# A change to a kernel

A Trainium2 kernel in raw Bass. Each change is traced through the code before it is run; then its result is given, and at the end why.

## The inputs

The reference program's inputs, by name, type and shape:

~~~text
x: float32 [3125, 256]
src: int32 [50000]
dst: int32 [50000]
edge_weight: float32 [50000]
L0_gnn_W_self: float32 [256, 256]
L0_gnn_W_neigh: float32 [256, 256]
L0_gnn_bias: float32 [256]
L0_ffn_ln_w: float32 [256]
L0_ffn_ln_b: float32 [256]
L0_ffn_W: float32 [256, 256]
L0_ffn_b: float32 [256]
~~~

## The kernel

This version passes the check below. Parts that the changes do not touch are left out, as marked.

~~~python
from contextlib import ExitStack
import concourse.bass as bass
from concourse import mybir
F32 = mybir.dt.float32
F16 = mybir.dt.float16
I32 = mybir.dt.int32
ALU = mybir.AluOpType
ACT = mybir.ActivationFunctionType
AX_X = mybir.AxisListType.X
def gnn_ffn_kernel(nc, x, src, dst, edge_weight, w_self, w_neigh, gnn_bias, ln_w, ln_b, w_ffn, b_ffn, out):
    N, C = x.shape
    E = src.shape[0]
    STEPS = 30
    LN_EPS = 1e-5
# ... lines 15 to 42 stand in the diff
        def sem(name):
# ... lines 44 to 59 stand in the diff
        rows_s = sb("rows_s", [128, 2, EG])
        src_i = sb("src_i", [128, 2, EG], I32)
        tab_cols = sb("tab_cols", [128, 4])
        tab_max = sb("tab_max", [128, 2])
        tab_int = sb("tab_int", [128, 2], I32)
        tab = sb("tab", [1, GROUPS, 2], I32)
        dstT = sb("dstT", [128, GROUPS + 1, 2])
        wT = sb("wT", [128, GROUPS + 1, 2])
        srcT = sb("srcT", [128, GROUPS * 2 + RING], I32)
        idx = sb("idx", [128, RING], I32)
        onehot = sb("onehot", [128, 2, 2, W])
# ... lines 71 to 77 stand in the diff
        wT_all = sb("wT_all", [128, 4, KC, C])
        w16 = sb("w16", [128, 2, KC, C], F16)
        rowsum = sb("rowsum", [128, 3, KC])
        rowmean = sb("rowmean", [128, 3, KC])
        lnw_bc = sb("lnw_bc", [128, C])
# ... lines 83 to 88 stand in the diff
        rstd = sb("rstd", [P, NT])
        ssq = sb("ssq", [P, NT])
        sd = sb("sd", [P, NT])
        var = sb("var", [P, NT])
        shift = sb("shift", [P, NT])
# ... lines 94 to 103 stand in the diff
        s_x = [sem(f"x_loaded_{g}") for g in range(NG)]
        s_par = sem("parameters_loaded")
        s_ident = sem("ident_made")
        s_cst = sem("constants_made")
        s_touch = sem("touch_made")
# ... lines 109 to 116 left out
        s_ln1w = sem("ln1_in_dram")
        s_wTt = sem("weights_transposed")
        s_wTe = sem("weights_evicted")
        s_fold = sem("weights_folded")
        s_bff = sem("ffn_bias_product")
# ... lines 122 to 125 left out
        s_selfe = sem("self_summed")
# ... lines 127 to 132 left out
        s_pad = sem("padding_made")
# ... lines 134 to 136 left out
        s_rw = sem("weight_sums_inverted")
# ... lines 138 to 141 left out
        s_np = sem("neigh_product")
        s_gsum = sem("gnn_row_summed")
        s_ss = sem("row_squares_summed")
        s_var = sem("x_variance_ready")
# ... lines 146 to 207 stand in the diff
            rest = table[RQ * EG:(GROUPS - 1) * EG].rearrange("(r k) -> r k", k=EG)
            eng.dma_start(tile[0:RQ - 1, 1, :], rest).then_inc(s, 16)
            tail = table[(GROUPS - 1) * EG:E].rearrange("(a k) -> a k", a=1)
            eng.dma_start(tile[RQ - 1:RQ, 1, 0:LAST], tail).then_inc(s, 16)
        def fill_edges(eng, table, tile, s):
            fill = table[E - (EG - LAST):E].rearrange("(a k) -> a k", a=1)
            eng.dma_start(tile[RQ - 1:RQ, 1, LAST:EG], fill).then_inc(s, 16)
# ... lines 215 to 221 stand in the diff
                sp.dma_start(w_raw[:, m, :, :], w.rearrange("(k p) c -> p k c", p=128)).then_inc(s_par, 16)
            sp.dma_start(lnw_bc[:], ln_w.rearrange("(a c) -> a c", a=1).broadcast_to([128, C])).then_inc(s_par, 16)
# ... lines 224 to 239 stand in the diff
            nc.gpsimd.memset(ident[:], 0.0).then_inc(s_pool, 1)
            pool.wait_ge(s_pool, 1)
            nc.gpsimd.affine_select(out=ident[:], in_=ident[:], compare_op=ALU.not_equal, fill=1.0, base=0,
                                    pattern=[[-1, 128]], channel_multiplier=1).then_inc(s_ident, 1)
            nc.gpsimd.memset(neighT[:, :, C:C + 1], 1.0 / (SHIFT * C)).then_inc(s_cst, 1)
            nc.gpsimd.iota(iota_f[:], pattern=[[1, SPAN]], base=0, channel_multiplier=0,
# ... lines 246 to 257 left out
            def layer_step(g):
                if g < NG:
                    pool.wait_ge(s_ss, (g + 1) * GT)
                    nc.gpsimd.tensor_scalar(ssq[:, rows_of(g)], ssq[:, rows_of(g)], EPS_NORM ** 2, None, ALU.max).then_inc(s_pool, 1)
                    pool.wait_ge(s_pool, g + 2)
                    nc.gpsimd.tensor_tensor(norm[:, rows_of(g)], ssq[:, rows_of(g)], mhalf[:, :], ALU.pow).then_inc(s_norm, 1)
                if 1 <= g <= NG:
# ... lines 265 to 291 stand in the diff
            fill_edges(act, src, src_i, s_src)
            act.wait_ge(s_dve, 1)
            load_edges(act, edge_weight, rows_w, s_wts)
            def deviation(g):
                act.wait_ge(s_var, g + 1)
                nc.scalar.activation(sd[:, rows_of(g)], var[:, rows_of(g)], ACT.Sqrt).then_inc(s_sd, 1)
            deviation(0)
            for g in range(NG - 1):
                deviation(g + 1)
                act.wait_ge(s_rec, 3 * g + 3)
                for t in range(g * GT, (g + 1) * GT):
                    nc.scalar.activation(work[:, t, :], x_sb[:, t, :], ACT.Identity, bias=shift[:, t:t + 1],
                                         scale=rstd[:, t:t + 1]).then_inc(s_ln1, 1)
# ... lines 305 to 320 left out
            def first_rows(g):
                act.wait_ge(s_shift, g + 1)
                for t in range(g * GT, (g + 1) * GT):
                    ins = nc.scalar.activation(y_sb[:, t, :], x_sb[:, t, :], ACT.Identity, bias=shift[:, t:t + 1],
                                               scale=rstd[:, t:t + 1])
                ins.then_inc(s_first, 1)
            def layer_step(g):
                if g < NG:
# ... lines 329 to 365 stand in the diff
            nc.vector.memset(wT[:, GROUPS, :], 0.0).then_inc(s_pad, 1)
            nc.vector.memset(tab_max[:], 0.0).then_inc(s_xnum, 1)
            def group_tables():
# ... lines 369 to 375 left out
                for q in range(2):
                    nc.vector.tensor_scalar(rows_d[0:RQ, q, :], rows_d[0:RQ, q, :], tab_cols[0:RQ, q:q + 1], None,
                                            ALU.subtract).then_inc(s_tabE, 1)
                dve.wait_ge(s_tabE, 6)
                nc.vector.tensor_scalar(small_i[0:RQ, 0, 0:2], tab_int[0:RQ, :], W_SHIFT, None,
                                        ALU.arith_shift_right).then_inc(s_tabE, 1)
                dve.wait_ge(s_tabE, 7)
# ... lines 383 to 389 stand in the diff
                for t in tiles:
                    nc.vector.bn_aggr(mv[:, t, :], st[:, t, :]).then_inc(s_stat0, 1)
                dve.wait_ge(s_stat0, (g + 1) * 2 * GT)
                nc.vector.tensor_scalar(var[:, rows_of(g)], mv[:, rows_of(g), 1], LN_EPS, None, ALU.add).then_inc(s_var, 1)
            def x_factors(g):
                rows = rows_of(g)
# ... lines 396 to 424 left out
            nc.vector.tensor_copy(dstT[:, 0:GROUPS, :].rearrange("p g h -> p h g"),
                                  psA[:, 1, 0:per].rearrange("p (h g) -> p h g", h=2)).then_inc(s_tabE, 1)
            dve.wait_ge(s_tabT, 2)
            nc.vector.tensor_copy(tab[:, :, :].rearrange("p g a -> p a g"), psB[0:1, 0, 0:2 * GROUPS].rearrange("p (a g) -> p a g", a=2)).then_inc(s_tabE, 1)
            dve.wait_ge(s_tabT, 3)
# ... lines 430 to 436 stand in the diff
            dve.wait_ge(s_fold, KC + 1)
            nc.vector.tensor_reduce(rowsum[:, 2, :], w_fold[:, :, :], AX_X, ALU.add).then_inc(s_fold, 1)
            dve.wait_ge(s_fold, KC + 2)
            nc.vector.tensor_scalar(rowmean[:, :, :], rowsum[:, :, :], 1.0 / C, None, ALU.mult).then_inc(s_fold, 1)
            dve.wait_ge(s_fold, KC + 3)
            for m in range(2):
                for k in range(KC):
# ... lines 444 to 450 stand in the diff
            dve.wait_ge(s_wTe, 4)
# ... lines 452 to 462 stand in the diff
            entry = [dve.alloc_register(f"vector_entry_{n}") for n in range(2 * RG)]
            dve.reg_mov(extra, 0)
            def make_onehot(o, g, k, s):
                for h in range(2):
                    nc.vector.tensor_scalar(o[:, h, :], iota_f[:, 0:W] if k is None else iota_f[:, bass.ds(k * W, W)],
                                            dstT[:, bass.ds(g, 1), h], wT[:, bass.ds(g, 1), h],
                                            ALU.is_equal, ALU.mult).then_inc(s, 1)
            def add_window(at, slot, s):
                cols = numT[:, :, bass.ds(at, W)]
                nc.vector.tensor_tensor(cols, cols, psB[:, slot, 0:KC * W].rearrange("p (c w) -> p c w", w=W),
                                        ALU.add).then_inc(s, 1)
            def self_sum(t, u):
# ... lines 475 to 481 stand in the diff
                with dve.Fori(first, end) as i:
                    dve.load(entry, tab[0:1, bass.ds(i * RG, RG), :].rearrange("a g b -> a (g b)"))
                    for j in range(RG):
                        g = i * RG + j
# ... lines 486 to 502 left out
                        if j % 2:
                            a = (j // 2) * SEG
                            nc.vector.tensor_copy(idx[:, a:a + SEG],
                                                  srcT[:, bass.ds((i + 1) * RING + a, SEG)]).then_inc(s_idx, 1)
                        if j in SUM_AT[0:tiles]:
                            self_sum(i * 2 + SUM_AT.index(j), SUM_AT.index(j))
# ... lines 509 to 524 stand in the diff
                    nc.vector.scalar_tensor_tensor(out=x_sb[:, t, :], in0=y_sb[:, t, :], scalar=norm[:, t:t + 1],
                                                   in1=x_sb[:, t, :], op0=ALU.mult, op1=ALU.add).then_inc(s_sum, 1)
                for t in range(g * GT, (g + 1) * GT):
                    dve.wait_ge(s_sum, 3 * g * GT + t % GT + 1)
                    nc.vector.bn_stats(st[:, t, :], x_sb[:, t, :]).then_inc(s_sum, 1)
                for t in range(g * GT, (g + 1) * GT):
                    dve.wait_ge(s_sum, (3 * g + 1) * GT + t % GT + 1)
# ... lines 532 to 535 left out
            def first_shift(g):
                dve.wait_ge(s_rstd1, g + 1)
                nc.vector.scalar_tensor_tensor(out=shift[:, rows_of(g)], in0=mv[:, rows_of(g), 0], scalar=-1.0,
                                               in1=rstd[:, rows_of(g)], op0=ALU.mult, op1=ALU.mult).then_inc(s_shift, 1)
            dve.wait_ge(s_selfe, NT + 2)
            def layer_step(g):
                if g < NG:
                    weight_sums(g)
                    layer_sum(g)
                if g >= LEAD:
# ... lines 546 to 616 stand in the diff
                return nc.tensor.transpose(o, i, ident[0:n, 0:n])
            pe.wait_ge(s_ident, 1)
            def transpose_table(o, table):
                for h in range(2):
                    for q in range(2):
                        at = h * GROUPS + q * RQ
                        mm = transpose(o[:, at:at + RQ], table[0:RQ, q, h * 128:(h + 1) * 128], RQ)
                return mm
            pe.wait_ge(s_idxE, 2)
            transpose_table(psA[:, 0, :], rows_s).then_inc(s_idxT, 1)
            pe.wait_ge(s_tabE, 8)
            transpose_table(psA[:, 1, :], rows_d).then_inc(s_tabT, 1)
            for c in range(4):
                mm = transpose(psB[0:1, 0, c * RQ:(c + 1) * RQ], tab_cols[0:RQ, c:c + 1], RQ)
# ... lines 631 to 637 stand in the diff
                if m >= 2:
                    pe.wait_ge(s_wTe, m - 1)
                for ki in range(KC):
                    for ko in range(KC):
                        w = w_raw[:, m, ko, ki * 128:(ki + 1) * 128] if m < 3 else w_fold[:, ko, ki * 128:(ki + 1) * 128]
                        mm = transpose(psB[:, m % 2, ki * C + ko * 128:ki * C + (ko + 1) * 128], w, 128)
                mm.then_inc(s_wTt, 1)
            pe.wait_ge(s_wTe, 4)
# ... lines 646 to 652 stand in the diff
            pe.reg_mov(extra, 0)
            def window(j, s):
                for c in range(KC):
                    for h in range(2):
                        rows = gath[:, 2 * j + h, c * 128:(c + 1) * 128]
                        mm = nc.tensor.matmul(psB[:, j % 2, c * W:(c + 1) * W], rows, onehot[:, j % 2, h, :],
                                              start=(h == 0), stop=(h == 1))
                mm.then_inc(s, 1)
            def self_transposes(t, u):
                pe.wait_ge(s_row, t + 1)
                for k in range(KC):
                    mm = transpose(psA[:, u, k * P:(k + 1) * P], row_slot[:, u, k * 128:(k + 1) * 128], P)
                mm.then_inc(s_xT, 1)
            def self_product(t, u):
                pe.wait_ge(s_xTe, t + 1)
                pe.wait_ge(s_selfe, t + 1)
                for k in range(KC):
                    mm = nc.tensor.matmul(psB[0:P, 2 + u, 0:C], lnT[:, u, k, :], wT_all[:, 0, k, :],
# ... lines 671 to 673 left out
            for first, end, tiles in RUNS:
                with pe.Fori(first, end) as i:
                    pe.load(entry, tab[0:1, bass.ds(i * RG, RG), :].rearrange("a g b -> a (g b)"))
                    for j in range(RG):
# ... lines 678 to 683 left out
                        with pe.If(count > 1):
                            with pe.Fori(1, count) as k:
                                pe.wait_ge(s_xoh, pe.snap(extra, min_val=0, max_val=GROUPS * SPAN // W) * 2 + 2)
# ... lines 687 to 689 left out
                            self_transposes(i * 2 + TRANSPOSE_AT.index(j), TRANSPOSE_AT.index(j))
                        if j in PRODUCT_AT[0:tiles]:
# ... lines 692 to 734 stand in the diff
    import numpy as _np
    import concourse.bacc as _bacc
# ... lines 737 to 748 left out
~~~

## The check

Each version is built for the chip and then run in the instruction-level simulator with its race detector on. The run must end, and the outputs must be finite and agree with the reference within bounds. A version can fail by a data race, a semaphore race, a deadlock, NaN or inf, wrong values, a read of memory that it has not written, or a refusal by the build. The simulator fills memory that was never written with NaN and refuses most reads of bytes that still belong to an earlier tile.

## Change 1, to the kernel above

~~~diff
--- before.py
+++ after.py
@@ -15,28 +15,31 @@
     EPS_WSUM = 1e-8
     EPS_NORM = 1e-12
     Y_SCALE = 100.0
-    P = 125
-    NT = N // P
-    PT = 128
+    P = 112
+    NT = -(-N // P)
     KC = C // 128
-    GT = 5
+    GT = 4
     NG = NT // GT
+    B = GT * P
+    FULL = (NT - 1) * P
+    TAIL = N - FULL
+    TAIL_A = 96
     W = 64
     W_SHIFT = 6
     EG = 256
     RQ = 98
     GROUPS = 2 * RQ
     LAST = E - (GROUPS - 1) * EG
-    SPAN = NT * PT
+    SPAN = 3200
     SHIFT = 0.25
     RING = 28
     RG = RING // 2
     SEG = 4
     SEGS = RING // SEG
     BODIES = GROUPS // RG
-    assert GT == 5 and SPAN >= N + W and N == NT * P and NT == NG * GT and C == 256 and 0 < LAST <= EG and E >= EG
-    assert NT * KC * P <= RING * C and GROUPS % RG == 0 and RING % SEG == 0 and 1 << W_SHIFT == W
-    ln1_dram = nc.dram_tensor("ln1_scratch", [N, C], F32, kind="Internal").ap()
+    assert GT == 4 and NG == 7 and SPAN >= N + W and SPAN >= NT * P and NT == NG * GT and C == 256 and 0 < LAST <= EG
+    assert GROUPS % RG == 0 and RING % SEG == 0 and 1 << W_SHIFT == W and TAIL_A < TAIL <= P and NT == 2 * BODIES
+    ln1_dram = nc.dram_tensor("ln1_scratch", [NT * P, C], F32, kind="Internal").ap()
     with ExitStack() as ctx:
         def sb(name, shape, dt=F32):
             return ctx.enter_context(nc.sbuf_tensor(name, shape, dt))
@@ -44,16 +47,22 @@
             return ctx.enter_context(nc.semaphore(name))
         x_sb = sb("x_sb", [P, NT, C])
         y_sb = sb("y_sb", [P, NT, C])
-        work = sb("work", [P, NT, C])
+        work_all = sb("work", [128, NT, C])
+        work = work_all[0:P, :, :]
         gath = sb("gath", [128, RING, C])
-        hT = gath[:, :, :].rearrange("p r c -> p (r c)").bitcast(F16)[:, 0:NT * KC * 2 * PT].rearrange(
-            "p (t k s n) -> p t k s n", t=NT, k=KC, s=2)[:, :, :, :, 0:P]
         row_slot = sb("row_slot", [P, 2, C])
         lnT = sb("lnT", [128, 2, KC, P])
         numT = sb("numT", [128, KC, SPAN])
-        h16 = numT[0:P, :, :].rearrange("p a c -> p (a c)").bitcast(F16)[:, 0:NT * 2 * C].rearrange(
-            "p (s t c) -> p s t c", t=NT, s=2)
         iota_f = sb("iota_f", [128, SPAN])
+        gath_flat = gath[:, :, :].rearrange("p r c -> p (r c)")
+        uT = gath_flat[:, 0:2 * KC * B].rearrange("p (r k n) -> p r k n", r=2, k=KC)
+        sqT = gath_flat[:, 2 * KC * B:4 * KC * B].rearrange("p (r k n) -> p r k n", r=2, k=KC)
+        loT = gath_flat[:, 4 * KC * B:RING * C].bitcast(F16)[:, 0:NG * KC * B].rearrange(
+            "p (g k n) -> p g k n", g=NG, k=KC)
+        hiT = iota_f[:, :].bitcast(F16)[:, 0:NG * KC * B].rearrange("p (g k n) -> p g k n", g=NG, k=KC)
+        sT = numT[:, :, :].rearrange("p k n -> p (k n)")[:, 0:NG * KC * B].rearrange("p (g k n) -> p g k n", g=NG, k=KC)
+        hnT = work_all[:, :, :].rearrange("p t c -> p (t c)")[:, 0:NG * KC * B].rearrange(
+            "p (g k n) -> p g k n", g=NG, k=KC)
         small_i = sb("small_i", [128, 2, EG], I32)
         rows_w = sb("rows_w", [128, 2, EG])
         rows_d = sb("rows_d", [128, 2, EG])
@@ -71,7 +80,7 @@
         touch = sb("touch", [128, 1])
         touched = sb("touched", [128, 1])
         ident = sb("ident", [128, 128])
-        ident16 = sb("ident16", [128, 128], F16)
+        ones_c = sb("ones_c", [128, 2, 32])
         neighT = sb("neighT", [128, KC, C + 1])
         w_raw = sb("w_raw", [128, 3, KC, C])
         w_fold = sb("w_fold", [128, KC, C])
@@ -83,6 +92,14 @@
         bias_bc = sb("bias_bc", [P, C])
         bff_bc = sb("bff_bc", [P, C])
         lnb_col = sb("lnb_col", [128, KC])
+        bff_col = sb("bff_col", [128, KC])
+        bcol = sb("bcol", [128, KC])
+        b100 = sb("b100", [128, KC])
+        zero_col = sb("zero_col", [128, 1])
+        sums = sb("sums", [128, 2, P])
+        mean2 = sb("mean2", [P, 2, GT])
+        vstep = sb("vstep", [P, 2, GT])
+        rstep = sb("rstep", [P, 2, GT])
         lnb_mat = sb("lnb_mat", [128, KC, P])
         st = sb("st", [P, NT, 6])
         mv = sb("mv", [P, NT, 2])
@@ -94,10 +111,15 @@
         norm = sb("norm", [P, NT])
         wsum = sb("wsum", [P, NT])
         mhalf = sb("mhalf", [P, GT])
-        var_step = sb("var_step", [P, NG, 4, GT])
-        ZB = 5
-        psA = ctx.enter_context(nc.psum_tensor("psA", [128, 3, 512], F32))
-        psB = ctx.enter_context(nc.psum_tensor("psB", [128, ZB, 512], F32))
+        ZB = 4
+        ps = ctx.enter_context(nc.psum_tensor("ps", [128, 8, 512], F32))
+        psA = ps[:, 0:3, :]
+        psB = ps[:, 3:8, :]
+        psN = ps[:, 4:8, :]
+        psZ = ps[:, 0:4, :]
+        psF = ps[:, 4:6, :]
+        psS = ps[:, 6, :].rearrange("p (r n) -> p r n", r=2)
+        psV = ps[:, 7, :].rearrange("p (r n) -> p r n", r=2)
         s_dst = sem("dst_loaded")
         s_src = sem("src_loaded")
         s_wts = sem("edge_weights_loaded")
@@ -146,62 +168,66 @@
         s_sd = sem("deviation_ready")
         s_rec = sem("x_rstd_ready")
         s_first = sem("first_rows_ready")
-        s_y = sem("rows_ready")
-        s_tanh = sem("tanh_ready")
-        s_u = [sem(f"u_ready_{g}") for g in range(NG)]
+        s_w16 = sem("split_weights_ready")
+        s_xb = sem("bias_added_to_residual")
+        s_z = [sem(f"z_chunk_{c}_ready") for c in range(KC)]
+        s_tanh = [sem(f"tanh_chunk_{c}_ready") for c in range(KC)]
+        s_u = [sem(f"u_chunk_{c}_ready") for c in range(KC)]
         s_silu = sem("silu_ready")
-        s_w16 = sem("split_weights_ready")
-        s_hi = [sem(f"high_part_ready_{g}") for g in range(NG)]
+        s_sq = sem("squares_ready")
+        s_sum2 = sem("column_sums_ready")
+        s_sume = sem("column_sums_evicted")
+        s_sumT = sem("column_sums_transposed")
+        s_m2 = sem("squared_means_ready")
+        s_v = sem("variances_ready")
+        s_rs = sem("rstd_ready")
+        s_fac = sem("factors_spread")
+        s_hn = sem("normalized_ready")
+        s_hi = sem("high_part_ready")
         s_lo = sem("low_part_ready")
-        s_bn = sem("stats_ready")
-        s_rstd = sem("rstd_ready")
-        s_dev = sem("variance_chain")
-        s_vare = sem("variance_ready")
         s_pool = sem("pool_chain")
-        s_hT = sem("h_transposed")
-        s_hTe = sem("hT_evicted")
-        s_z = sem("ffn_product")
+        s_zr = sem("last_product_rows")
         s_res = sem("result_ready")
         s_out = sem("out_written")
         block = ctx.enter_context(nc.Block())
-        x_dram = x.rearrange("(t p) c -> p t c", p=P)
-        ln1_out = ln1_dram.rearrange("(t p) c -> p t c", p=P)
-        out_dram = out.rearrange("(t p) c -> p t c", p=P)
-        psT = psA[:, :, :].rearrange("p b c -> p (b c)").bitcast(F16).rearrange("p (m n) -> p m n", n=PT)
-        PAIRS = [(0, 2), (2, 4), (4, 5)]
-        NP = len(PAIRS)
-        HI_ON_ACT = (0, 2, 4)
-        U_ON_POOL = (2, 4)
+        K_LAST = (STEPS - 1) * NG
         K_END = STEPS * NG
+        UNROLL = 2 * NG
         FOLDED = KC + 3 + 4 * KC
         LEAD = 2
-        LAG = 4
         def rows_of(g):
             return slice(g * GT, (g + 1) * GT)
-        def z_bank(g, n):
-            return (g * NP + n) % ZB
-        def before(k, g, d, start, end):
-            if end and g - d >= 0:
-                return None
-            if start and g - d < 0:
-                return None
-            return k - d, (g - d) % NG
-        def ffn_slots(eng, slot, layer_step=None):
+        def move_rows(eng, dram, tile, g, s, store):
+            def move(d, t):
+                if store:
+                    eng.dma_start(d, t).then_inc(s, 16)
+                else:
+                    eng.dma_start(t, d).then_inc(s, 16)
+            full = dram[0:FULL, :].rearrange("(t p) c -> p t c", p=P)
+            if g < NG - 1:
+                move(full[:, rows_of(g), :], tile[:, rows_of(g), :])
+            else:
+                move(full[:, g * GT:NT - 1, :], tile[:, g * GT:NT - 1, :])
+                move(dram[FULL:FULL + TAIL_A, :], tile[0:TAIL_A, NT - 1, :])
+                move(dram[FULL + TAIL_A:N, :], tile[TAIL_A:TAIL, NT - 1, :])
+        def ffn_slots(slot, eng, layer_step=None):
             if layer_step:
-                for i in range(LEAD):
+                for i in range(NG + LEAD):
                     layer_step(i)
-            for g in range(NG):
-                if layer_step:
-                    layer_step(g + LEAD)
-                slot(g, g, True, False)
-            with eng.Fori(1, STEPS) as it:
-                for g in range(NG):
-                    slot(it * NG + g, g, False, False)
-            for g in range(LAG):
-                slot(K_END + g, g, False, True)
-        RUNS = [(0, NT // 2, 2), (NT // 2, NT // 2 + 1, 1), (NT // 2 + 1, BODIES, 0)]
+            for q in range(NG):
+                slot(q, q)
+            with eng.Fori(0, (STEPS - 2) // 2) as it:
+                for i in range(NG, NG + UNROLL):
+                    slot(it * UNROLL + i, i)
+            for q in range(K_LAST, K_END):
+                slot(q, q)
+        def lagged(q, d):
+            return not isinstance(q, int) or 0 <= q - d < K_LAST
+        def wait_block(eng, s, q, d):
+            if not isinstance(q, int) or q - d >= 0:
+                eng.wait_ge(s, q - d + 1 if isinstance(q, int) else q + (1 - d))
+        RUNS = [(0, BODIES, 2)]
         TRANSPOSE_AT, PRODUCT_AT, SUM_AT = (2, 9), (4, 11), (5, 12)
-        assert NT % 2 == 1 and BODIES > NT // 2 + 1
         def load_edges(eng, table, tile, s):
             full = table[0:RQ * EG].rearrange("(r k) -> r k", k=EG)
             eng.dma_start(tile[0:RQ, 0, :], full).then_inc(s, 16)
@@ -215,7 +241,9 @@
         @block.sync
         def _(sp):
             for g in range(NG):
-                sp.dma_start(x_sb[:, g * GT:(g + 1) * GT, :], x_dram[:, g * GT:(g + 1) * GT, :]).then_inc(s_x[g], 16)
+                if g == NG - 1:
+                    sp.wait_ge(s_touch, 2)
+                move_rows(sp, x, x_sb, g, s_x[g], False)
             load_edges(sp, dst, small_i, s_dst)
             fill_edges(sp, dst, small_i, s_dst)
             for m, w in enumerate((w_self, w_neigh, w_ffn)):
@@ -224,16 +252,18 @@
             sp.dma_start(bias_bc[:], gnn_bias.rearrange("(a c) -> a c", a=1).broadcast_to([P, C])).then_inc(s_par, 16)
             sp.dma_start(bff_bc[:], b_ffn.rearrange("(a c) -> a c", a=1).broadcast_to([P, C])).then_inc(s_par, 16)
             sp.dma_start(lnb_col[:], ln_b.rearrange("(k p) -> p k", p=128), allow_slow_non_contiguous=True).then_inc(s_par, 16)
+            sp.dma_start(bff_col[:], b_ffn.rearrange("(k p) -> p k", p=128), allow_slow_non_contiguous=True).then_inc(s_par, 16)
+            ln1_out = ln1_dram.rearrange("(t p) c -> p t c", p=P)
             for g in range(NG):
                 if g < NG - 1:
                     sp.wait_ge(s_ln1, (g + 1) * GT)
                 else:
                     sp.wait_ge(s_ln1v, GT)
-                sp.dma_start(ln1_out[:, g * GT:(g + 1) * GT, :], work[:, g * GT:(g + 1) * GT, :]).then_inc(s_ln1w, 16)
+                sp.dma_start(ln1_out[:, rows_of(g), :], work[:, rows_of(g), :]).then_inc(s_ln1w, 16)
             for g in range(NG):
-                sp.wait_ge(s_res, g + 1)
-                sp.dma_start(out_dram[:, g * GT:(g + 1) * GT, :], y_sb[:, g * GT:(g + 1) * GT, :]).then_inc(s_out, 16)
-            sp.wait_ge(s_out, 16 * NG)
+                sp.wait_ge(s_res, 2 * g + 2)
+                move_rows(sp, out, x_sb, g, s_out, True)
+            sp.wait_ge(s_out, 16 * (NG + 2))
             sp.wait_ge(s_ln1w, 16 * NG)
         @block.gpsimd
         def _(pool):
@@ -265,27 +295,27 @@
                     n = g - 1
                     pool.wait_ge(s_var, NG + n + 1)
                     nc.gpsimd.tensor_tensor(rstd[:, rows_of(n)], var[:, rows_of(n)], mhalf[:, :], ALU.pow).then_inc(s_rstd1, 1)
-            def low_part(k, g):
-                pool.wait_ge(s_hi[g], k + (NG - g))
-                nc.gpsimd.tensor_tensor(h16[:, 1, rows_of(g), :], work[:, rows_of(g), :], h16[:, 0, rows_of(g), :],
-                                        ALU.subtract).then_inc(s_lo, 1)
-            def sum_u(k, g):
-                if g in U_ON_POOL:
-                    pool.wait_ge(s_tanh, k + 1)
-                    nc.gpsimd.tensor_tensor(work[:, rows_of(g), :], work[:, rows_of(g), :], y_sb[:, rows_of(g), :],
-                                            ALU.add).then_inc(s_u[g], NG)
-            def rstd_of(k, g):
-                pool.wait_ge(s_vare, k + 1)
-                nc.gpsimd.tensor_tensor(rstd[:, rows_of(g)], var_step[:, g, 3, :], mhalf[:, :], ALU.pow).then_inc(s_rstd, 1)
-            def slot(k, g, start, end):
-                if not end:
-                    sum_u(k, g)
-                if b := before(k, g, 3, start, end):
-                    rstd_of(*b)
-                if b := before(k, g, 1, start, end):
-                    low_part(*b)
+            def bias_residual(g):
+                pool.wait_ge(s_first, g + 1)
+                nc.gpsimd.tensor_tensor(x_sb[:, rows_of(g), :], x_sb[:, rows_of(g), :],
+                                        bff_bc[:, :].unsqueeze(1).broadcast_to([P, GT, C]), ALU.add).then_inc(s_xb, 1)
+            def rstd_of(q, b, r):
+                wait_block(pool, s_v, q, b)
+                wait_block(pool, s_fac, q, b + 2)
+                nc.gpsimd.tensor_tensor(rstep[:, r, :], vstep[:, r, :], mhalf[:, :], ALU.pow).then_inc(s_rs, 1)
+            def low_part(q, b, g):
+                wait_block(pool, s_hn, q, b)
+                wait_block(pool, s_hi, q, b)
+                nc.gpsimd.tensor_tensor(loT[:, g, :, :], hnT[:, g, :, :], hiT[:, g, :, :], ALU.subtract).then_inc(s_lo, 1)
+            def slot(q, i):
+                if isinstance(q, int) and q < NG:
+                    bias_residual(q)
+                if lagged(q, 3):
+                    rstd_of(q, 3, (i - 3) % 2)
+                if lagged(q, 4):
+                    low_part(q, 4, (i - 4) % NG)
             pool.wait_ge(s_cst, 3)
-            ffn_slots(pool, slot, layer_step)
+            ffn_slots(slot, pool, layer_step)
         @block.scalar
         def _(act):
             load_edges(act, src, src_i, s_src)
@@ -329,37 +359,52 @@
                     squares(g)
                 if g >= LEAD:
                     first_rows(g - LEAD)
-            def evict(k, g):
-                act.wait_ge(s_hT, k + 1)
-                nc.scalar.copy(hT[:, rows_of(g), :, :, :].rearrange("p j k s n -> p (j k s) n"),
-                               psT[:, 0:GT * KC * 2, 0:P]).then_inc(s_hTe, 1)
-            def tanh_rows(k, g, start):
-                if start:
-                    act.wait_ge(s_first, g + 1)
-                else:
-                    act.wait_ge(s_y, (k - NG) * NP + (NP + ZB))
-                nc.scalar.activation(work[:, rows_of(g), :], y_sb[:, rows_of(g), :], ACT.Tanh, scale=1.0 / Y_SCALE).then_inc(s_tanh, 1)
-            def silu_rows(k, g):
-                act.wait_ge(s_u[g], k + (NG - g))
-                nc.scalar.activation(work[:, rows_of(g), :], work[:, rows_of(g), :], ACT.Silu, scale=1.0 / Y_SCALE).then_inc(s_silu, 1)
-            def high_part(k, g):
-                if g in HI_ON_ACT:
-                    act.wait_ge(s_silu, k + 1)
-                    act.wait_ge(s_np, NT)
-                    nc.scalar.copy(h16[:, 0, rows_of(g), :], work[:, rows_of(g), :]).then_inc(s_hi[g], NG)
-            def slot(k, g, start, end):
-                if not end:
-                    tanh_rows(k, g, start)
-                if b := before(k, g, 3, start, end):
-                    evict(*b)
-                if b := before(k, g, 1, start, end):
-                    silu_rows(*b)
-                if b := before(k, g, 1, start, end):
-                    high_part(*b)
-            ffn_slots(act, slot, layer_step)
+            def tanh_chunk(q, i, c):
+                wait_block(act, s_z[c], q, 0)
+                first = isinstance(q, int) and q < NG
+                nc.scalar.activation(uT[:, i % 2, c, :], psZ[:, (i % 2) * KC + c, 0:B], ACT.Tanh,
+                                     bias=zero_col[:, 0:1] if first else bcol[:, c:c + 1],
+                                     scale=1.0 / Y_SCALE).then_inc(s_tanh[c], 1)
+            def silu_rows(q, i):
+                for c in range(KC):
+                    wait_block(act, s_u[c], q, 0)
+                wait_block(act, s_hi, q, NG)
+                nc.scalar.activation(sT[:, i % NG, :, :], uT[:, i % 2, :, :], ACT.Silu, scale=1.0 / Y_SCALE).then_inc(s_silu, 1)
+            def square_rows(q, i):
+                wait_block(act, s_silu, q, 0)
+                wait_block(act, s_sum2, q, 2)
+                nc.scalar.activation(sqT[:, i % 2, :, :], sT[:, i % NG, :, :], ACT.Square).then_inc(s_sq, 1)
+            def evict_sums(q, b, r):
+                wait_block(act, s_sum2, q, b)
+                wait_block(act, s_sumT, q, b + 2)
+                nc.scalar.copy(sums[:, r, :], psS[:, r, 0:P]).then_inc(s_sume, 1)
+            def square_means(q, b, r):
+                wait_block(act, s_sumT, q, b)
+                wait_block(act, s_v, q, b + 2)
+                nc.scalar.activation(mean2[:, r, :], psV[0:P, r, 0:32 * GT].rearrange("p (j m) -> p j m", j=GT)[:, :, 0],
+                                     ACT.Square).then_inc(s_m2, 1)
+            def slot(q, i):
+                live = lagged(q, 0)
+                if live:
+                    tanh_chunk(q, i, 0)
+                    tanh_chunk(q, i, 1)
+                if lagged(q, 3):
+                    square_means(q, 3, (i - 3) % 2)
+                if lagged(q, 2):
+                    evict_sums(q, 2, (i - 2) % 2)
+                if live:
+                    silu_rows(q, i)
+                    square_rows(q, i)
+            ffn_slots(slot, act, layer_step)
         @block.vector
         def _(dve):
             nc.vector.memset(touch[:], 0.0).then_inc(s_touch, 1)
+            nc.vector.memset(x_sb[:, NT - 1, :], 0.0).then_inc(s_touch, 1)
+            nc.vector.memset(zero_col[:], 0.0).then_inc(s_pad, 1)
+            nc.vector.memset(ones_c[:], 0.0).then_inc(s_pad, 1)
+            dve.wait_ge(s_pad, 2)
+            nc.vector.memset(ones_c[:, 0, 0:16], 1.0 / C).then_inc(s_pad, 1)
+            nc.vector.memset(ones_c[:, 1, 16:32], 1.0 / C).then_inc(s_pad, 1)
             nc.vector.memset(rows_w[:], 0.0).then_inc(s_dve, 1)
             nc.vector.memset(srcT[:], 0).then_inc(s_idxE, 1)
             nc.vector.memset(dstT[:, GROUPS, :], 0.0).then_inc(s_pad, 1)
@@ -383,7 +428,7 @@
                 nc.vector.tensor_scalar(tab_cols[0:RQ, 2:4], small_i[0:RQ, 0, 0:2], 1.0, None, ALU.add).then_inc(s_tabE, 1)
             def x_stats(g):
                 tiles = range(g * GT, (g + 1) * GT)
-                dve.wait_ge(s_x[g], 16)
+                dve.wait_ge(s_x[g], 16 if g < NG - 1 else 48)
                 for t in tiles:
                     nc.vector.bn_stats(st[:, t, :], x_sb[:, t, :]).then_inc(s_stat0, 1)
                 dve.wait_ge(s_stat0, g * 2 * GT + GT)
@@ -430,7 +475,7 @@
             nc.vector.tensor_copy(wT[:, 0:GROUPS, :].rearrange("p g h -> p h g"),
                                   psB[:, 1, 0:per].rearrange("p (h g) -> p h g", h=2)).then_inc(s_tabE, 1)
             dve.wait_ge(s_tabE, 11)
-            dve.wait_ge(s_par, 7 * 16)
+            dve.wait_ge(s_par, 8 * 16)
             for k in range(KC):
                 nc.vector.tensor_tensor(w_fold[:, k, :], w_raw[:, 2, k, :], lnw_bc[:, :], ALU.mult).then_inc(s_fold, 1)
             nc.vector.tensor_reduce(rowsum[:, 0:2, :], w_raw[:, 0:2, :, :], AX_X, ALU.add).then_inc(s_fold, 1)
@@ -444,7 +489,7 @@
                     nc.vector.tensor_scalar(w_raw[:, m, k, :], w_raw[:, m, k, :], rowmean[:, m, k:k + 1], None,
                                             ALU.subtract).then_inc(s_fold, 1)
             for k in range(KC):
-                nc.vector.tensor_scalar(w_fold[:, k, :], w_fold[:, k, :], rowmean[:, 2, k:k + 1], Y_SCALE * float(C) ** 0.5,
+                nc.vector.tensor_scalar(w_fold[:, k, :], w_fold[:, k, :], rowmean[:, 2, k:k + 1], Y_SCALE,
                                         ALU.subtract, ALU.mult).then_inc(s_fold, 1)
             for k in range(KC):
                 nc.vector.tensor_copy(lnb_mat[:, k, :], lnb_col[:, k:k + 1].broadcast_to([128, P])).then_inc(s_fold, 1)
@@ -452,11 +497,12 @@
             nc.vector.tensor_copy(w16[:, 0, :, :], wT_all[:, 3, :, :]).then_inc(s_w16, 1)
             dve.wait_ge(s_w16, 1)
             nc.vector.tensor_tensor(w16[:, 1, :, :], wT_all[:, 3, :, :], w16[:, 0, :, :], ALU.subtract).then_inc(s_w16, 1)
-            nc.vector.tensor_copy(ident16[:, :], ident[:, :]).then_inc(s_w16, 1)
             dve.wait_ge(s_bff, 1)
             nc.vector.tensor_tensor(bff_bc[:, :], bff_bc[:, :], psB[0:P, 0, 0:C], ALU.add).then_inc(s_fold, 1)
-            dve.wait_ge(s_fold, FOLDED + 1)
-            nc.vector.tensor_scalar(bff_bc[:, :], bff_bc[:, :], Y_SCALE, None, ALU.mult).then_inc(s_fold, 1)
+            dve.wait_ge(s_bff, 2)
+            nc.vector.tensor_tensor(bcol[:, :], bff_col[:, :], psB[:, 1, 0:KC], ALU.add).then_inc(s_fold, 1)
+            dve.wait_ge(s_fold, FOLDED + 2)
+            nc.vector.tensor_scalar(b100[:, :], bcol[:, :], Y_SCALE, None, ALU.mult).then_inc(s_fold, 1)
             dve.sem_inc(s_selfe, 2)
             extra = dve.alloc_register("vector_extra_windows")
             column = dve.alloc_register("window_column")
@@ -475,7 +521,7 @@
                 dve.wait_ge(s_self, t + 1)
                 nc.vector.tensor_tensor(y_sb[:, bass.ds(t, 1), :].rearrange("p a c -> p (a c)"), psB[0:P, 2 + u, 0:C],
                                         bias_bc[:, :], ALU.add).then_inc(s_selfe, 1)
-            dve.wait_ge(s_pad, 2)
+            dve.wait_ge(s_pad, 6)
             dve.wait_ge(s_cst, 3)
             make_onehot(onehot[:, 0, :, :], 0, None, s_oh)
             for first, end, tiles in RUNS:
@@ -509,16 +555,14 @@
             def weight_sums(g):
                 rows = rows_of(g)
                 dve.wait_ge(s_np, (g + 1) * GT)
-                nc.vector.tensor_scalar(wsum[:, rows], psB[0:P, :, C], EPS_WSUM, None, ALU.max).then_inc(s_rw, 1)
+                nc.vector.tensor_scalar(wsum[:, rows], psN[0:P, :, C], EPS_WSUM, None, ALU.max).then_inc(s_rw, 1)
                 dve.wait_ge(s_rw, 2 * g + 1)
                 nc.vector.reciprocal(wsum[:, rows], wsum[:, rows]).then_inc(s_rw, 1)
                 dve.wait_ge(s_rw, 2 * g + 2)
             def layer_sum(g):
                 for t in range(g * GT, (g + 1) * GT):
-                    nc.vector.scalar_tensor_tensor(out=y_sb[:, t, :], in0=psB[0:P, t % ZB, 0:C], scalar=wsum[:, t:t + 1],
+                    nc.vector.scalar_tensor_tensor(out=y_sb[:, t, :], in0=psN[0:P, t % ZB, 0:C], scalar=wsum[:, t:t + 1],
                                                    in1=y_sb[:, t, :], op0=ALU.mult, op1=ALU.add).then_inc(s_gsum, 1)
-                if g == NG - 1:
-                    dve.sem_inc(s_y, ZB)
             def residual(g):
                 dve.wait_ge(s_norm, g + 1)
                 for t in range(g * GT, (g + 1) * GT):
@@ -546,71 +590,47 @@
                     first_shift(g - LEAD)
                 if 1 <= g <= NG:
                     residual(g - 1)
-            def sum_u(k, g):
-                if g not in U_ON_POOL:
-                    dve.wait_ge(s_tanh, k + 1)
-                    nc.vector.tensor_tensor(work[:, rows_of(g), :], work[:, rows_of(g), :], y_sb[:, rows_of(g), :],
-                                            ALU.add).then_inc(s_u[g], NG)
-            def high_part(k, g):
-                if g in HI_ON_ACT:
-                    return
-                dve.wait_ge(s_silu, k + 1)
-                dve.wait_ge(s_np, NT)
-                nc.vector.tensor_copy(h16[:, 0, rows_of(g), :], work[:, rows_of(g), :]).then_inc(s_hi[g], NG)
-            def stats(k, g):
-                dve.wait_ge(s_silu, k + 1)
-                for t in range(g * GT, (g + 1) * GT):
-                    nc.vector.bn_stats(st[:, t, :], work[:, t, :]).then_inc(s_bn, 1)
-            def differences(k, g):
-                sg = st[:, rows_of(g), :]
-                dve.wait_ge(s_bn, k * GT + GT)
-                nc.vector.tensor_tensor(var_step[:, g, 0, :], sg[:, :, 1], sg[:, :, 4], ALU.subtract).then_inc(s_dev, 1)
-                nc.vector.scalar_tensor_tensor(out=var_step[:, g, 1, :], in0=sg[:, :, 2], scalar=C * LN_EPS, in1=sg[:, :, 5],
-                                               op0=ALU.add, op1=ALU.add).then_inc(s_dev, 1)
-            def square(k, g):
-                dve.wait_ge(s_dev, k * 3 + 1)
-                nc.vector.scalar_tensor_tensor(out=var_step[:, g, 2, :], in0=var_step[:, g, 0, :], scalar=C / 4.0, in1=var_step[:, g, 0, :],
-                                               op0=ALU.mult, op1=ALU.mult).then_inc(s_dev, 1)
-            def variance(k, g):
-                dve.wait_ge(s_dev, k * 3 + 3)
-                nc.vector.tensor_tensor(var_step[:, g, 3, :], var_step[:, g, 2, :], var_step[:, g, 1, :], ALU.add).then_inc(s_vare, 1)
-            def next_rows(k, g, n):
-                a, b = PAIRS[n]
-                dve.wait_ge(s_z, k * NP + (n + 1))
-                for j in range(a, b):
-                    ins = nc.vector.scalar_tensor_tensor(
-                        out=y_sb[:, g * GT + j, :], in0=psB[0:P, z_bank(g, n), (j - a) * C:(j - a + 1) * C],
-                        scalar=rstd[:, g * GT + j:g * GT + j + 1], in1=bff_bc[:, :], op0=ALU.mult, op1=ALU.add)
-                ins.then_inc(s_y, 1)
-            def result(g):
-                dve.wait_ge(s_y, (K_END - NG + g + 1) * NP + ZB)
-                nc.vector.scalar_tensor_tensor(out=y_sb[:, rows_of(g), :], in0=y_sb[:, rows_of(g), :], scalar=1.0 / Y_SCALE,
-                                               in1=x_sb[:, rows_of(g), :], op0=ALU.mult, op1=ALU.add).then_inc(s_res, 1)
-            def slot(k, g, start, end):
-                if end:
-                    result(g)
-                b2, b3 = before(k, g, 3, start, end), before(k, g, LAG, start, end)
-                if b2:
-                    differences(*b2)
-                if b3:
-                    dve.wait_ge(s_rstd, b3[0] + 1)
-                    next_rows(*b3, 0)
-                if b2:
-                    square(*b2)
-                if b3:
-                    next_rows(*b3, 1)
-                if b2:
-                    variance(*b2)
-                if b3:
-                    next_rows(*b3, 2)
-                if b := before(k, g, 2, start, end):
-                    stats(*b)
-                if not end:
-                    sum_u(k, g)
-                if b := before(k, g, 1, start, end):
-                    high_part(*b)
-            ffn_slots(dve, slot, layer_step)
-            result(NG - 1)
+            def sum_u(q, i, c):
+                wait_block(dve, s_tanh[c], q, 0)
+                first = isinstance(q, int) and q < NG
+                nc.vector.scalar_tensor_tensor(out=uT[:, i % 2, c, :], in0=psZ[:, (i % 2) * KC + c, 0:B],
+                                               scalar=zero_col[:, 0:1] if first else b100[:, c:c + 1],
+                                               in1=uT[:, i % 2, c, :], op0=ALU.add, op1=ALU.add).then_inc(s_u[c], 1)
+            def factors(r):
+                return psF[:, r, 0:B].unsqueeze(1).broadcast_to([128, KC, B])
+            def normalize(q, b, r, g):
+                wait_block(dve, s_fac, q, b)
+                nc.vector.tensor_tensor(hnT[:, g, :, :], sT[:, g, :, :], factors(r), ALU.mult).then_inc(s_hn, 1)
+            def high_part(q, b, r, g):
+                nc.vector.tensor_tensor(hiT[:, g, :, :], sT[:, g, :, :], factors(r), ALU.mult).then_inc(s_hi, 1)
+            def variance(q, b, r):
+                wait_block(dve, s_m2, q, b)
+                wait_block(dve, s_rs, q, b + 2)
+                nc.vector.scalar_tensor_tensor(out=vstep[:, r, :],
+                                               in0=psV[0:P, r, 0:32 * GT].rearrange("p (j m) -> p j m", j=GT)[:, :, 16],
+                                               scalar=LN_EPS, in1=mean2[:, r, :], op0=ALU.add, op1=ALU.subtract).then_inc(s_v, 1)
+            def result(g, n):
+                dve.wait_ge(s_zr, g * 2 + n + 1)
+                rows = x_sb[:, g * GT + 2 * n:g * GT + 2 * n + 2, :].rearrange("p t c -> p (t c)")
+                nc.vector.scalar_tensor_tensor(out=rows, in0=psZ[0:P, (g % 2) * 2 + n, :], scalar=1.0 / Y_SCALE,
+                                               in1=rows, op0=ALU.mult, op1=ALU.add).then_inc(s_res, 1)
+            def slot(q, i):
+                live = lagged(q, 0)
+                if live:
+                    sum_u(q, i, 0)
+                else:
+                    result(q - K_LAST, 0)
+                if lagged(q, 4):
+                    normalize(q, 4, (i - 4) % 2, (i - 4) % NG)
+                if live:
+                    sum_u(q, i, 1)
+                else:
+                    result(q - K_LAST, 1)
+                if lagged(q, 4):
+                    high_part(q, 4, (i - 4) % 2, (i - 4) % NG)
+                if lagged(q, 3):
+                    variance(q, 3, (i - 3) % 2)
+            ffn_slots(slot, dve, layer_step)
         @block.tensor
         def _(pe):
             def transpose(o, i, n):
@@ -631,7 +651,7 @@
             mm.then_inc(s_tabT, 1)
             pe.wait_ge(s_wts, 48)
             transpose_table(psB[:, 1, :], rows_w).then_inc(s_tabT, 1)
-            pe.wait_ge(s_par, 7 * 16)
+            pe.wait_ge(s_par, 8 * 16)
             pe.wait_ge(s_tabE, 11)
             pe.wait_ge(s_fold, FOLDED)
             for m in range(4):
@@ -646,7 +666,12 @@
             for k in range(KC):
                 mm = nc.tensor.matmul(psB[0:P, 0, 0:C], lnb_mat[:, k, :], wT_all[:, 2, k, :], start=(k == 0), stop=(k == KC - 1))
             mm.then_inc(s_bff, 1)
-            pe.wait_ge(s_fold, FOLDED + 1)
+            for d in range(KC):
+                for k in range(KC):
+                    mm = nc.tensor.matmul(psB[:, 1, d:d + 1], wT_all[:, 2, k, d * 128:(d + 1) * 128], lnb_col[:, k:k + 1],
+                                          start=(k == 0), stop=(k == KC - 1))
+            mm.then_inc(s_bff, 1)
+            pe.wait_ge(s_fold, FOLDED + 2)
             pe.wait_ge(s_cst, 3)
             extra = pe.alloc_register("tensor_extra_windows")
             entry = [pe.alloc_register(f"tensor_entry_{n}") for n in range(2 * RG)]
@@ -692,43 +717,86 @@
                             self_product(i * 2 + PRODUCT_AT.index(j), PRODUCT_AT.index(j))
             pe.wait_ge(s_num, GROUPS + 1)
             pe.wait_ge(s_xnum, pe.snap(extra, min_val=0, max_val=GROUPS * SPAN // W) + 1)
+            pe.wait_ge(s_selfe, NT + 2)
             for t in range(NT):
                 if t >= ZB:
                     pe.wait_ge(s_gsum, t - ZB + 1)
                 for k in range(KC):
-                    mm = nc.tensor.matmul(psB[0:P, t % ZB, 0:C + 1], numT[:, k, t * P:(t + 1) * P], neighT[:, k, :],
+                    mm = nc.tensor.matmul(psN[0:P, t % ZB, 0:C + 1], numT[:, k, t * P:(t + 1) * P], neighT[:, k, :],
                                           start=(k == 0), stop=(k == KC - 1))
                 mm.then_inc(s_np, 1)
             pe.wait_ge(s_gsum, NT)
-            def transposes(k, g):
-                pe.wait_ge(s_lo, k + 1)
+            TERMS = [(c, wp, part) for part, wp in ((0, 0), (0, 1), (1, 0)) for c in range(KC)]
+            def first_chunk(q, i, d):
+                if q >= 2:
+                    pe.wait_ge(s_u[d], q - 1)
+                if d == 0:
+                    pe.wait_ge(s_first, q + 1)
                 for j in range(GT):
-                    for c in range(KC):
-                        for part in range(2):
-                            mm = nc.tensor.transpose(psT[:, (j * KC + c) * 2 + part, 0:P],
-                                                     h16[:, part, g * GT + j, c * 128:(c + 1) * 128],
-                                                     ident16[0:P, 0:P])
-                mm.then_inc(s_hT, 1)
-            def products(k, g):
-                pe.wait_ge(s_hTe, k + 1)
-                for n, (a, b) in enumerate(PAIRS):
-                    pe.wait_ge(s_y, k * NP + (n + 1))
-                    for j in range(a, b):
-                        terms = [(c, hp, wp) for c in range(KC) for hp, wp in ((0, 0), (0, 1), (1, 0))]
-                        for c, hp, wp in terms:
-                            mm = nc.tensor.matmul(psB[0:P, z_bank(g, n), (j - a) * C:(j - a + 1) * C],
-                                                  hT[:, g * GT + j, c, hp, :], w16[:, wp, c, :],
-                                                  start=((c, hp, wp) == terms[0]), stop=((c, hp, wp) == terms[-1]))
-                    mm.then_inc(s_z, 1)
-            def slot(k, g, start, end):
-                if b := before(k, g, 4, start, end):
-                    products(*b)
-                if b := before(k, g, 2, start, end):
-                    if c := before(k, g, 3, start, end):
-                        pe.wait_ge(s_hTe, c[0] + 1)
-                    transposes(*b)
-            pe.wait_ge(s_w16, 3)
-            ffn_slots(pe, slot)
+                    mm = transpose(psZ[:, (i % 2) * KC + d, j * P:(j + 1) * P], y_sb[:, q * GT + j, d * 128:(d + 1) * 128], P)
+                mm.then_inc(s_z[d], 1)
+            def chunk(q, i, d):
+                wait_block(pe, s_u[d], q, 2)
+                g = i % NG
+                if d == 0:
+                    wait_block(pe, s_hi, q, NG)
+                    wait_block(pe, s_lo, q, NG)
+                for n, (c, wp, part) in enumerate(TERMS):
+                    mm = nc.tensor.matmul(psZ[:, (i % 2) * KC + d, 0:B], w16[:, wp, c, d * 128:(d + 1) * 128],
+                                          (loT if part else hiT)[:, g, c, :], start=(n == 0), stop=(n == len(TERMS) - 1))
+                mm.then_inc(s_z[d], 1)
+            def last_rows(q, n):
+                g = q - K_LAST
+                if q - 2 < K_LAST:
+                    pe.wait_ge(s_u[n], q - 1)
+                else:
+                    pe.wait_ge(s_res, (g - 2) * 2 + n + 1)
+                if n == 0:
+                    pe.wait_ge(s_hi, q - NG + 1)
+                    pe.wait_ge(s_lo, q - NG + 1)
+                for j in (2 * n, 2 * n + 1):
+                    for m, (c, wp, part) in enumerate(TERMS):
+                        mm = nc.tensor.matmul(psZ[0:P, (g % 2) * 2 + n, (j % 2) * C:(j % 2 + 1) * C],
+                                              (loT if part else hiT)[:, g, c, j * P:(j + 1) * P], w16[:, wp, c, :],
+                                              start=(m == 0), stop=(m == len(TERMS) - 1))
+                mm.then_inc(s_zr, 1)
+            def column_sums(q, b, r, g):
+                wait_block(pe, s_sq, q, b)
+                wait_block(pe, s_sume, q, b + 2)
+                parts = [(src, row, c) for src, row in ((sT[:, g, :, :], 0), (sqT[:, r, :, :], 1)) for c in range(KC)]
+                for n, (src, row, c) in enumerate(parts):
+                    for j in range(GT):
+                        mm = nc.tensor.matmul(psS[32 * j:32 * j + 32, r, 0:P], ones_c[:, row, :], src[:, c, j * P:(j + 1) * P],
+                                              start=(n == 0), stop=(n == len(parts) - 1), tile_position=(0, 32 * j))
+                mm.then_inc(s_sum2, 1)
+            def sums_to_rows(q, b, r):
+                wait_block(pe, s_sume, q, b)
+                wait_block(pe, s_v, q, b + 2)
+                transpose(psV[0:P, r, 0:128], sums[:, r, :], 128).then_inc(s_sumT, 1)
+            def spread_factors(q, b, r):
+                wait_block(pe, s_rs, q, b)
+                wait_block(pe, s_hi, q, b + 2)
+                for j in range(GT):
+                    mm = transpose(psF[:, r, j * P:(j + 1) * P], rstep[:, r, j:j + 1].broadcast_to([P, 128]), P)
+                mm.then_inc(s_fac, 1)
+            def main(q, i, d):
+                if isinstance(q, int) and q < NG:
+                    first_chunk(q, i, d)
+                elif isinstance(q, int) and q >= K_LAST:
+                    last_rows(q, d)
+                else:
+                    chunk(q, i, d)
+            def slot(q, i):
+                main(q, i, 0)
+                if lagged(q, 3):
+                    sums_to_rows(q, 3, (i - 3) % 2)
+                if lagged(q, 4):
+                    spread_factors(q, 4, (i - 4) % 2)
+                main(q, i, 1)
+                if lagged(q, 1):
+                    column_sums(q, 1, (i - 1) % 2, (i - 1) % NG)
+            pe.wait_ge(s_w16, 2)
+            ffn_slots(slot, pe)
 _INS = ['x', 'src', 'dst', 'edge_weight', 'L0_gnn_W_self', 'L0_gnn_W_neigh', 'L0_gnn_bias', 'L0_ffn_ln_w',
         'L0_ffn_ln_b', 'L0_ffn_W', 'L0_ffn_b']
 def kernel(**inputs):
~~~

### Trace

1. Hunks in order.
 - Constants: P 125 to 112, GT 5 to 4, B = GT * P. SPAN is fixed at 3200; ln1_dram grows to NT * P rows.
 - Buffers: work becomes a view of work_all. uT, sqT, loT lie in gath, hiT in iota_f, sT in numT, hnT in work_all. ident16 goes; ones_c is added.
 - Small tiles: bff_col, bcol, b100, zero_col, sums, mean2, vstep, rstep.
 - PSUM: one tensor ps of 8 banks. psA 0-2, psB 3-7, psN 4-7, psZ 0-3, psF 4-5, psS 6, psV 7.
 - Semaphores: a new set per chunk and per stage. ffn_slots is unrolled by 14.
 - Sync: tail moves, s_touch wait, eighth parameter load, stores from x_sb.
 - Pool: bias_residual, rstd_of, low_part. Scalar: tanh_chunk, silu_rows, square_rows, evict_sums, square_means.
 - Vector: pads, bcol and b100, sum_u, normalize, high_part, variance, result.
 - Tensor: bias column product, first_chunk, chunk, last_rows, column_sums, sums_to_rows, spread_factors.

2. Shapes. The old lines SPAN = NT * 128, NT == NG * GT and SPAN >= N + W are not values, but `assert ... NG == 7` and `NT == 2 * BODIES` fix NT = 2 * (196 // 14) = 28. N then lies in 27 * 112 + 97 .. 3136, so FULL = 3024. B = 448 and a block has KC * B = 896 columns.

3. Do the aliases fit? gath holds 28 * 256 = 7168 floats. uT and sqT take 1792 each, leaving 3584 floats or 7168 fp16, against 7 * 896 = 6272. hiT has 6400 fp16, sT 6400 floats and hnT 7168 floats, each against 6272. All fit. x, y and work grow by 3 KiB each if NT was 25; the full SBUF total is left open.

4. Are the tail rows of x_sb defined? `nc.vector.memset(x_sb[:, NT - 1, :], 0.0).then_inc(s_touch, 1)` is the second increment, and sync does `sp.wait_ge(s_touch, 2)` before the last group. That group has three DMAs, and x_stats waits 48. Padding rows are zero, with LN_EPS in the variance, so they stay finite. The stores count 6 + 3 = 9 = NG + 2 DMAs. This agrees.

5. s_pad: zero_col and ones_c give 2, the two ones_c halves 4, dstT and wT pads 6; the wait is 6. s_fold: FOLDED, then bff_bc and bcol make FOLDED + 2, which the tensor engine awaits before reusing those banks. The column product writes psB[:, 1] (bank 4) while bank 3 is read, and w transposes there are closed by `pe.wait_ge(s_wTe, 4)`. Its second start clears bits, not column 0's data, as the Trainium skill's PSUM page has it.

6. s_xb has no printed waiter. bias_residual runs in the first 7 Pool slots, before any rstd_of whose s_rs the tensor engine awaits; result comes about 200 slots later behind that chain. The chain supplies an order.

7. Middle trip, q = 20 (i = 20). chunk writes psZ banks 0 and 1 after s_u >= 19, so block 18's sum_u, the last reader of banks 0 and 1, is over. tanh waits s_z >= 21, sum_u waits s_tanh >= 21. hiT slot 6 was filled by block 13; the waits s_hi and s_lo >= 14 cover it. In the loop q = it * 14 + i, so i % 2 and i % 7 equal q % 2 and q % 7. The steady state holds for psZ.

8. First trips: q = 0 and 1 need no bank wait, because `pe.wait_ge(s_gsum, NT)` precedes them and earlier bank users are over. first_chunk at q = 2 waits s_u >= 1, block 0. Correct.

9. Do the circular waits close? Vector variance of block k sits in slot k+3 and needs s_m2 from Scalar slot k+3, which needs s_sumT from tensor slot k+3, which needs s_sume from Scalar slot k+2. Pool then gives s_rs, and tensor slot k+4 spreads. Every edge goes to an earlier point, so no cycle appears.

10. psS and psV each hold both slots r in one bank. Can two engines be in bank 6 at once? evict_sums(k) reads half r in Scalar slot k+2, behind tanh of block k+2. column_sums(k+1) writes the other half in tensor slot k+2, waiting s_sq(k+1) and s_sume(k-1) only. Nothing orders the two. Disjoint columns do not help: the Trainium skill's PSUM page says any two engines on the same bank and quadrant at once collide. Likewise bank 7: sums_to_rows(k+1) waits s_v(k-1), not variance(k). A possible bank conflict on these lines, depending on timing and on what the detector counts.

11. The seam from loop to tail. K_LAST = 29 * 7 = 203. The loop's last block is q = 202, with it = 13, i = 20, so chunk writes psZ banks 0 and 1. Then slot(203, 203) calls last_rows with g = 0, whose output is `psZ[0:P, (g % 2) * 2 + n, ...]`: banks 0 and 1 again. Parity is taken from g, and 203 is odd, so the alternation slips by one.

12. Does the wait cover that? `if q - 2 < K_LAST: pe.wait_ge(s_u[n], q - 1)` asks for s_u[0] >= 202, which block 201 completes. Block 201 lived in banks 2 and 3. Block 202's tanh reads bank 0, and sum_u reads it again after tanh; its increment would be the 203rd. The other waits at n = 0 are s_hi and s_lo >= 197, block 196, done around slot 200.

13. Does program order on the tensor engine help? Between chunk(202, 0) and last_rows(203, 0) it runs sums_to_rows(199), spread_factors(198), chunk(202, 1) and column_sums(201). column_sums waits s_sq >= 202, meaning block 201's squares, which Scalar issues before tanh of block 202. So none of these reaches tanh or sum_u of block 202. last_rows(203, 0) may overwrite partitions 0-111 of bank 0 while tanh_chunk(202, 0) or sum_u(202, 0) still reads it. Unordered write against read of the same bytes.

14. Later tail trips: q = 204 takes banks 2 and 3, with s_u >= 203, sufficient. q = 205 waits s_res >= 1, the result of g = 0 in bank 0. Only 203 is exposed.

15. Weighing: same-byte accesses in psZ bank 0 at q = 203 are unordered on every schedule, independent of the detector's view of banks. The shared banks 6 and 7 come earlier in time and fall in the same class. Wrong values would be a consequence, but the race should be reported first. Forecast: a data race in PSUM.

Verdict before the run: it fails with a data race (chance of passing: 4 in 100).

### Result

The version failed with a data race.

~~~text
PsumBankConflict: PSUM bank conflict (core 0): PE WRITE(ps) and the earlier Activation READ(ps) both use PSUM bank 6, partitions 0-31, and nothing orders them: the earlier instruction is Activation instruction #166 and engine PE is only synchronized with Activation instructions through #163.
Prior Instruction I-671 : ACT TensorCopy wait:S[column_sums_ready]>=1 out=[dt.float32@sums_set:[[224, 128], [1, 112]]] in=[dt.float32@ps_set+3072:[[4096, 128], [1, 112]]]  update:S[column_sums_evicted]++1
Current Instruction I-3670 :  PE Matmult wait:S[squares_ready]>=2 out=[dt.float32@ps_set+3328:[[4096, 32], [1, 112]]] in=[dt.float32@numT_set+896:[[6400, 128], [1, 112]], dt.float32@ones_c_set:[[64, 128], [1, 32]]] start_tensor_calc=True stop_tensor_calc=False tile_size=(128, 32) tile_position=(0, 0) 
~~~

## Trying a fix

Step 10 found it: I-671 is evict_sums(0) reading half 0 of bank 6, and I-3670 is column_sums(1) writing half 1. Both shared banks need a one-block wait distance. The patch also mends the parity slip of steps 11 to 13.

~~~diff
--- before.py
+++ after.py
@@ -613,5 +613,5 @@
                 dve.wait_ge(s_zr, g * 2 + n + 1)
                 rows = x_sb[:, g * GT + 2 * n:g * GT + 2 * n + 2, :].rearrange("p t c -> p (t c)")
-                nc.vector.scalar_tensor_tensor(out=rows, in0=psZ[0:P, (g % 2) * 2 + n, :], scalar=1.0 / Y_SCALE,
+                nc.vector.scalar_tensor_tensor(out=rows, in0=psZ[0:P, ((K_LAST + g) % 2) * 2 + n, :], scalar=1.0 / Y_SCALE,
                                                in1=rows, op0=ALU.mult, op1=ALU.add).then_inc(s_res, 1)
             def slot(q, i):
@@ -757,5 +757,5 @@
                 for j in (2 * n, 2 * n + 1):
                     for m, (c, wp, part) in enumerate(TERMS):
-                        mm = nc.tensor.matmul(psZ[0:P, (g % 2) * 2 + n, (j % 2) * C:(j % 2 + 1) * C],
+                        mm = nc.tensor.matmul(psZ[0:P, (q % 2) * 2 + n, (j % 2) * C:(j % 2 + 1) * C],
                                               (loT if part else hiT)[:, g, c, j * P:(j + 1) * P], w16[:, wp, c, :],
                                               start=(m == 0), stop=(m == len(TERMS) - 1))
@@ -763,5 +763,5 @@
             def column_sums(q, b, r, g):
                 wait_block(pe, s_sq, q, b)
-                wait_block(pe, s_sume, q, b + 2)
+                wait_block(pe, s_sume, q, b + 1)
                 parts = [(src, row, c) for src, row in ((sT[:, g, :, :], 0), (sqT[:, r, :, :], 1)) for c in range(KC)]
                 for n, (src, row, c) in enumerate(parts):
@@ -772,5 +772,5 @@
             def sums_to_rows(q, b, r):
                 wait_block(pe, s_sume, q, b)
-                wait_block(pe, s_v, q, b + 2)
+                wait_block(pe, s_v, q, b + 1)
                 transpose(psV[0:P, r, 0:128], sums[:, r, :], 128).then_inc(s_sumT, 1)
             def spread_factors(q, b, r):
~~~

Bank 6 is now rewritten only after the previous block's eviction, and bank 7 only after its variance, which follows square_means. The tighter waits could deadlock, but both producers come after work the tensor engine has already issued: Scalar's eviction needs only earlier parts of the same slot, and variance sits one slot back. Block 203 takes banks 2 and 3, freed by block 201. A fault in left-out lines or the numerical bounds remains the main risk. Chance of passing: 84 in 100.

The patched version gave wrong values.

~~~text
output 0 (3125, 256): relative error 6.703e-01 (under 2e-2 is asked for); farthest at (1275, 222): -1.5087621212005615 for 2.331902503967285
~~~

### A second try, on top of the first

The run no longer stops on bank 6, so that conflict is gone and wrong values, which it hid, now show. The parity repair also treated a symptom. The old schedule ran blocks 0 to STEPS * NG - 1, each with tanh, silu and a product: 30 products per row. The new one gives rounds 1 to 28 a product in the loop, q = 7 to 202, and last_rows adds one: 29. Round 0 only transposes y_sb in first_chunk, so the change's `K_LAST = (STEPS - 1) * NG` drops a step. The last products belong at q = 210 to 216. A repair must raise both limits and issue blocks 203 to 209, which the 14 double trips do not reach. Issuing them after the loop keeps the unroll of 14.

~~~diff
--- before.py
+++ after.py
@@ -191,6 +191,6 @@
         s_out = sem("out_written")
         block = ctx.enter_context(nc.Block())
-        K_LAST = (STEPS - 1) * NG
-        K_END = STEPS * NG
+        K_LAST = STEPS * NG
+        K_END = (STEPS + 1) * NG
         UNROLL = 2 * NG
         FOLDED = KC + 3 + 4 * KC
@@ -220,5 +220,5 @@
                 for i in range(NG, NG + UNROLL):
                     slot(it * UNROLL + i, i)
-            for q in range(K_LAST, K_END):
+            for q in range(K_LAST - NG, K_END):
                 slot(q, q)
         def lagged(q, d):
~~~

Blocks 203 to 209 become a thirtieth round of tanh, silu and normalization, then last_rows makes product 30. The first block after the loop is still 203, so every count continues. K_LAST is now 210, which is even, so the earlier parity edits equal the original bank choice: block 210 takes banks 0 and 1 after block 208's sum_u. Seven more unrolled slots enlarge the program. A second numerical fault, or one in left-out lines, is the remaining risk. Chance of passing: 90 in 100.

The patched version passed the check.

The last run bears out the 30-step count, and no conflict is reported on bank 6; the patched version was not run on a chip. The patch cures both faults. It gives up the overlap of one block's `column_sums` with the preceding block's eviction, and of `sums_to_rows` with the preceding `variance`. The bank 7 wait was not tested alone. With K_LAST at 210 the parity edits choose the same banks as `(g % 2)`.

## Why change 1 failed

The rule that decides the first fault is in the Trainium skill's PSUM page: guard by bank and quadrant, not by address. Before the change, `pe.wait_ge(s_hTe, c[0] + 1)` made each group's transposes wait until Scalar had evicted the preceding group from the same banks.

The second fault follows another rule: a block that makes no product does not complete a step. Step m of the recurrence is the product at q = 7 * m to 7 * m + 6, so 30 steps put the last products at q = 210 to 216. The old kernel closed every round with its own product, so `K_END = STEPS * NG` was enough there.

On the chip the failing version would be wrong for its missing step alone, and the bank conflict can add to that: that page reports `PSUM_COLLISION`, mostly with wrong data for the reader, when a TensorE write and a ScalarE read overlap in one bank and quadrant. How often these two overlap was not measured.

The trace in hindsight. Step 10 decided it; with k = 0 it names the reported pair exactly. Bank 7 there, and the parity slip of steps 11 to 13, recount correctly for K_LAST = 203, but no run reported either. The patched version awaits `s_v` at `b + 1`, and with K_LAST = 210 the slip cannot arise.

Step 6 is false in "before any rstd_of": `rstd_of` for block 0 issues in Pool slot 3, ahead of `bias_residual(4)` to `(6)`. Its later chain still orders them.

Missed: the number of steps. Step 11 computed K_LAST = 29 * 7 = 203 and took it as given. The second run shows that 29 steps exceed the bounds, by a relative error of 6.703e-01 against 2e-2. Step 15 expected wrong values only as a consequence of the race; they had this cause of their own.

Step 3 left the SBUF total open; this version built.

To carry over. When two buffers of a pipeline are placed as halves of one PSUM bank, check that each TensorE write is ordered against the other half's readers too, by its own wait or through a chain, since a wait two blocks back covers only the same half. When a pipeline is rearranged, recount the products per row against the old kernel, not only the blocks: `K_END = STEPS * NG` was the same formula in both, and a step was still missing.
